# A change to a kernel

A Trainium2 kernel in raw Bass for eight cores. Each change is traced through the code before it is run; then its result is given, and at the end why.

## The inputs

From the reference program:

~~~python
kernel_name = 'mk_sandwich_d1_jaxref_1024_27425e'
def setup_inputs(seed: int = 0):
    np.random.seed(seed)
    _w = jnp.asarray
    def _L0_attn_setup():
        import jax, jax.numpy as jnp
        import numpy as np
        NUM_HEADS = 16
        WINDOW = 256
        def _sliding_window_attn(x, wq, wk, wv, wo):
            B, S, D = x.shape
            H, W = (NUM_HEADS, WINDOW)
            Dh = D // H
            nb = S // W
            def proj(w):
                y = (x @ w.T).reshape(B, nb, W, H, Dh)
                return y.transpose(0, 3, 1, 2, 4)
            q = proj(wq)
            k = proj(wk)
            v = proj(wv)
            zpad = jnp.zeros((B, H, 1, W, Dh), dtype=x.dtype)
            kpad = jnp.concatenate([zpad, k], axis=2)
            vpad = jnp.concatenate([zpad, v], axis=2)
            k2 = jnp.concatenate([kpad[:, :, :-1], kpad[:, :, 1:]], axis=3)
            v2 = jnp.concatenate([vpad[:, :, :-1], vpad[:, :, 1:]], axis=3)
            scores = jnp.einsum('bhjqd,bhjkd->bhjqk', q, k2) / jnp.sqrt(jnp.asarray(Dh, dtype=x.dtype))
            qi = jnp.arange(W)[:, None]
            ki = jnp.arange(2 * W)[None, :]
            band = (ki >= qi + 1) & (ki <= qi + W)
            kpos_ok = (jnp.arange(nb)[:, None, None] - 1) * W + ki[None] >= 0
            mask = band[None] & kpos_ok
            neg = jnp.finfo(scores.dtype).min
            scores = jnp.where(mask[None, None], scores, neg)
            attn = jax.nn.softmax(scores, axis=-1)
            out = jnp.einsum('bhjqk,bhjkd->bhjqd', attn, v2)
            out = out.transpose(0, 2, 3, 1, 4).reshape(B, S, D)
            return out @ wo.T
        key = jax.random.key(seed)
        k1, k2, k3, k4, k5 = jax.random.split(key, 5)
        B, S, D = (2, 4096, 1024)
        scale = 0.02
        return {'x': jax.random.normal(k1, (B, S, D), dtype=jnp.float32), 'wq': jax.random.normal(k2, (D, D), dtype=jnp.float32) * scale, 'wk': jax.random.normal(k3, (D, D), dtype=jnp.float32) * scale, 'wv': jax.random.normal(k4, (D, D), dtype=jnp.float32) * scale, 'wo': jax.random.normal(k5, (D, D), dtype=jnp.float32) * scale}
    _L0_attn_in = _L0_attn_setup()
    def _L0_ffn_setup():
        import jax, jax.numpy as jnp
        import numpy as np
        INPUT_SIZE = 1024
        OUTPUT_SIZE = 1024
        key = jax.random.key(seed)
        kx, kt, kp, ktn, kpn = jax.random.split(key, 5)
        x = jax.random.normal(kx, (8, 2048, INPUT_SIZE), dtype=jnp.float32)
        theta = jax.random.normal(kt, (INPUT_SIZE, OUTPUT_SIZE), dtype=jnp.float32) * 0.02
        phi = jax.random.normal(kp, (INPUT_SIZE, OUTPUT_SIZE), dtype=jnp.float32) * 0.02
        theta_noise = jax.random.normal(ktn, (INPUT_SIZE, OUTPUT_SIZE), dtype=jnp.float32) * 0.01
        phi_noise = jax.random.normal(kpn, (INPUT_SIZE, OUTPUT_SIZE), dtype=jnp.float32) * 0.01
        return {'x': x, 'theta': theta, 'phi': phi, 'theta_noise': theta_noise, 'phi_noise': phi_noise}
    _L0_ffn_in = _L0_ffn_setup()
    _d = {
        "L0_attn_x": _L0_attn_in["x"],
        "L0_attn_wq": _L0_attn_in["wq"],
        "L0_attn_wk": _L0_attn_in["wk"],
        "L0_attn_wv": _L0_attn_in["wv"],
        "L0_attn_wo": _L0_attn_in["wo"],
        "L0_ffn_theta": _L0_ffn_in["theta"],
        "L0_ffn_phi": _L0_ffn_in["phi"],
        "L0_ffn_theta_noise": _L0_ffn_in["theta_noise"],
        "L0_ffn_phi_noise": _L0_ffn_in["phi_noise"],
    }
    _x0 = _d["L0_attn_x"]
    _d["L0_attn_x"] = jax.random.normal(jax.random.fold_in(jax.random.key(seed), 1), (16, 2048, 1024), dtype=_x0.dtype)
    del _x0
    return _d
~~~

## The kernel

This version passes the check below. Parts that the changes do not touch are left out, as marked.

~~~python
import contextlib
import numpy as np
import ml_dtypes
import concourse.bass as bass
import concourse.mybir as mybir
from concourse.bass_utils import run_bass_kernel_spmd
F32 = mybir.dt.float32
BF16 = mybir.dt.bfloat16
AF = mybir.ActivationFunctionType
ALU = mybir.AluOpType
AX = mybir.AxisListType
D = 1024
DH = 64
W = 256
KC = 8
# ... lines 16 to 23 left out
class Prog:
# ... lines 25 to 28 left out
    def wait(self, *toks):
        for tok in toks:
            if tok is None:
                continue
            ctr, val = tok
            if self.seen.get(ctr, 0) < val:
                self.seen[ctr] = val
                self.ops.append((None, ctr.sem, val))
    def do(self, fn):
        self.ops.append((fn, None, 0))
    def inc(self, fn):
        self.ctr.v += 1
        self.ops.append((fn, self.ctr.sem, 1))
        return (self.ctr, self.ctr.v)
# ... lines 43 to 46 left out
    def turn(self, ctr, out, in_):
# ... lines 48 to 50 left out
    def emit(self, eng):
        for fn, sem, n in self.ops:
            if fn is None:
                eng.wait_ge(sem, n)
            elif sem is None:
# ... lines 56 to 58 left out
def build_nc(seqs=2, nblk=8):
    NB = seqs * nblk
# ... lines 61 to 64 left out
    w_d = [nc.dram_tensor(n, [D, D], F32, kind="ExternalInput").ap()
           for n in ["wkT", "wqT", "wvT", "woT"]]
    tr_d = [[nc.dram_tensor(n, [D, D], F32, kind="ExternalInput").ap() for n in p]
# ... lines 68 to 72 left out
    trig_d = nc.dram_tensor("trig", [2, 2, 128, KC * D], BF16).ap()
    sums_d = nc.dram_tensor("sums", [2, 2, 128, 8192], BF16).ap()
    with contextlib.ExitStack() as ctx:
        E = ctx.enter_context
        wreg = [E(nc.sbuf_tensor(f"wreg{i}", [128, 16384], BF16)) for i in range(4)]
        x_sb = E(nc.sbuf_tensor("x_sb", [128, 2048], F32))
        xth = E(nc.sbuf_tensor("xth", [128, 2048], BF16))
        xtl = E(nc.sbuf_tensor("xtl", [128, 2048], BF16))
        q_sb = E(nc.sbuf_tensor("q_sb", [128, 2048], F32))
        k_sb = E(nc.sbuf_tensor("k_sb", [128, 4096], F32))
        v_sb = E(nc.sbuf_tensor("v_sb", [128, 4096], F32))
        p_sb = E(nc.sbuf_tensor("p_sb", [128, 1536], F32))
        pt_sb = E(nc.sbuf_tensor("pt_sb", [128, 1536], F32))
        aoh = E(nc.sbuf_tensor("aoh", [128, 2048], BF16))
        aol = E(nc.sbuf_tensor("aol", [128, 2048], BF16))
        o_sb = E(nc.sbuf_tensor("o_sb", [128, 1024], F32))
        r_sb = E(nc.sbuf_tensor("r_sb", [128, 2048], F32))
        xnh = E(nc.sbuf_tensor("xnh", [128, 2048], BF16))
        mask = E(nc.sbuf_tensor("mask_s", [128, 256], F32))
        eye = E(nc.sbuf_tensor("eye_s", [128, 128], F32))
# ... lines 93 to 99 stand in the diff
        c_const = new("d_const")
        c_x = [new(f"d_x{i}") for i in range(2)]
        c_xt = [new(f"d_xt{i}") for i in range(2)]
        c_w = [new(f"d_w{i}") for i in range(6)]
# ... lines 104 to 108 left out
        c_cs = [new(f"d_cs{i}") for i in range(2)]
        c_res = [new(f"d_res{i}") for i in range(2)]
        c_y = [new(f"d_y{i}") for i in range(2)]
        c_ws = [new(f"d_ws{i}") for i in range(2)]
# ... lines 113 to 127 stand in the diff
                r0 = blk * W + tt * 128
                tok["x", tt] = sp.dma(c_x[tt], x_sb[:, tt * 1024:(tt + 1) * 1024], src[r0:r0 + 128, :])
        load_x(x_d, 0)
        sp.dma(c_const, cst[:], cst_d)
        sp.dma(c_const, eye[:], eye_d)
        t_const = sp.dma(c_const, mask[:], mask_d)
        ac.wait(t_const)
        ac.inc(lambda e: e.activation(stats[:, 220:221], eye[:, 0:1], AF.Copy))
        def ln_stats(src, base, i, waits):
            dv.wait(*waits)
            for h in range(2):
                o = base + i * 12 + h * 6
                t = dv.inc(lambda e, o=o, h=h: e.bn_stats(
                    stats[:, o:o + 6], src[:, h * 512:(h + 1) * 512]))
            return t
        def ln_rstd(base, n, t):
# ... lines 144 to 152 left out
            po.wait(t, t_const)
# ... lines 154 to 161 left out
        def ln_x(split=True):
# ... lines 163 to 170 left out
            def high(i):
                hi = xnh[:, i * 1024:(i + 1) * 1024]
                ac.wait(*tok["xn", i], tok.get("xt_done"))
                tok["xn", i] = (ac.inc(lambda e: e.activation(hi, halves[i], AF.Copy)),)
            def low(i):
                hi = xnh[:, i * 1024:(i + 1) * 1024]
                lo = x_sb[:].bitcast(BF16)[:, i * 2048:i * 2048 + 1024]
                th = tok["xn", i][0]
                dv.wait(th)
                tl = dv.inc(lambda e: e.scalar_tensor_tensor(
                    lo, halves[i], 1.0, hi, op0=ALU.mult, op1=ALU.subtract))
                tok["xn", i] = (th, tl)
            parts = [lambda: stat(0), lambda: stat(1), rstd, lambda: app(0), lambda: app(1)]
# ... lines 184 to 188 left out
        def xt_fill(f, waits):
            dsth, dstl = xts[0]
            b = TB[f % 2]
            pe.wait(*tok["xn", 0], *tok["xn", 1], t_const, *bfree[b])
            t = None
            for i in range(4):
                kc, tt = 2 * f + i // 2, i % 2
                t = pe.inc(lambda e, i=i, kc=kc, tt=tt, b=b: e.transpose(
                    bank[b][:, i * 128:(i + 1) * 128],
                    x_sb[:, tt * 1024 + kc * 128:tt * 1024 + (kc + 1) * 128], eye[:]))
            dh = dsth[:, f * 512:(f + 1) * 512]
            dl = dstl[:, f * 512:(f + 1) * 512]
            ac.wait(t, *waits)
            th = ac.inc(lambda e, b=b: e.activation(dh, bank[b][:], AF.Copy))
            dv.wait(th, *waits)
            tl = dv.inc(lambda e, b=b: e.scalar_tensor_tensor(
                dl, bank[b][:], 1.0, dh, op0=ALU.mult, op1=ALU.subtract))
            bfree[b] = (tl,)
            tok["xt", 0, f] = (th, tl)
            tok["xt_pe"] = t
# ... lines 209 to 216 left out
        def xt_first():
            dsth, dstl = xts[0]
            done = [None] * 4
# ... lines 220 to 226 left out
            for f in range(4):
                dh, dl = dsth[:, f * 512:(f + 1) * 512], dstl[:, f * 512:(f + 1) * 512]
                ac.wait(done[f])
                th = ac.inc(lambda e, f=f, dh=dh: e.activation(dh, bank[4 + f][:], AF.Copy))
                dv.wait(th)
                tl = dv.inc(lambda e, f=f, dh=dh, dl=dl: e.scalar_tensor_tensor(
                    dl, bank[4 + f][:], 1.0, dh, op0=ALU.mult, op1=ALU.subtract))
                bfree[4 + f] = (tl,)
                tok["xt", 0, f] = (th, tl)
            tok["xt_pe"] = done[3]
        def xt_rows(par, waits):
            xlo = x_sb[:].bitcast(BF16)
            sp.wait(*waits, *tok["xn", 0], *tok["xn", 1])
            for tt in range(2):
                for dst, src in zip(xts[par], (xnh[:, tt * 1024:(tt + 1) * 1024],
                                               xlo[:, tt * 2048:tt * 2048 + 1024])):
                    out = dst.rearrange("p (k t) -> p k t", t=256)[:, :, tt * 128:(tt + 1) * 128]
                    t = sp.turn(c_xt[par], out, src)
            for f in range(4):
                tok["xt", par, f] = (t,)
            tok["xt_done"] = t
# ... lines 248 to 277 stand in the diff
                sc = 1.0
# ... lines 279 to 347 stand in the diff
                t = ln_stats(o_sb[:], LN_O, 0, [te])
                st["t"] = ln_rstd(LN_O, 1, t)
            def app():
                tn = ln_apply(o_sb[:], o_sb[:], LN_O, 0, st["t"])
                r = r_sb[:, tt * 1024:(tt + 1) * 1024]
                po.wait(tn, tok["r"])
                ta = po.inc(lambda e: e.tensor_tensor(r, r, o_sb[:], ALU.add))
                tok["o_free"] = ta
                r0 = g * W + tt * 128
                sp.wait(ta)
                tok["x2"] = sp.dma(c_x2, x2_d[r0:r0 + 128, :], r)
            return [stat, app]
        def tiles(g, qs):
            return (range(2 - qs, 3) if g % nblk == 0 else range(3))
        def unit(e, qs):
            return (2 * e + qs) * 384
        def scores(g, hp, qs):
# ... lines 365 to 372 stand in the diff
            if not j0 and g % 2 == 1:
                pieces.append((0, 384, 0, qs * 128))
            else:
                if not j0:
                    pieces.append((0, k0, (g - 1) % 2, qs * 128))
                pieces.append((max(k0, c0), 384, g % 2, max(k0, c0) - k0))
            t = None
            for n, (a, b, buf, tk) in enumerate(pieces):
                for e2 in range(2):
                    lq = q_sb[64 * e2:64 * e2 + 64, hp * 256 + qs * 128:hp * 256 + qs * 128 + 128]
                    o = hp * 512 + buf * 256 + tk
                    rk = k_sb[64 * e2:64 * e2 + 64, o:o + b - a]
                    t = pe.inc(lambda e, sb=sbk[e2], a=a, b=b, lq=lq, rk=rk: e.matmul(
                        bank[sb][:, a:b], lq, rk, start=True, stop=True))
# ... lines 387 to 391 left out
            for e2 in range(2):
                pu = p_sb[:, unit(e2, qs) + c0:unit(e2, qs) + c1]
                sc = bank[sbk[e2]][:, c0:c1]
# ... lines 395 to 403 left out
                ac.wait(tm, tok.get(("t", qs)))
# ... lines 405 to 410 left out
            po.wait(texp, tr)
# ... lines 412 to 415 left out
        def transposes(g, hp, qs):
            ps = tiles(g, qs)
            c0 = ps[0] * 128
            for e2 in range(2):
                u = unit(e2, qs)
                b = TB[e2]
                pe.wait(tok["p", e2, qs], *bfree[b])
                t = None
                for p in ps:
                    t = pe.inc(lambda e, p=p, u=u, b=b: e.transpose(
                        bank[b][:, p * 128:(p + 1) * 128], p_sb[:, u + p * 128:u + (p + 1) * 128], eye[:]))
                tok["t", qs] = t
                dst, src = pt_sb[:, u + c0:u + 384], bank[b][:, c0:384]
                if e2 == 0:
                    ac.wait(t, tok.get("av_last"))
                    te = ac.inc(lambda e, dst=dst, src=src: e.activation(dst, src, AF.Copy))
                else:
                    dv.wait(t, tok.get("av_last"))
                    te = dv.inc(lambda e, dst=dst, src=src: e.tensor_copy(dst, src))
                bfree[b] = (te,)
# ... lines 436 to 442 stand in the diff
            t = None
            both = (0, 256)
            plan = [(cv, 256, 768, both), (cv + 1024, 640, 768, (128, 256))]
            if not j0:
                plan = [(pv + 1024, 128, 640, both), plan[0], (pv, 0, 128, (0, 128)), plan[1]]
            for n, (vo, a, z, (q0, q1)) in enumerate(plan):
                for e2 in range(2):
                    lv = v_sb[:, vo + (2 * hp + e2) * DH:vo + (2 * hp + e2 + 1) * DH]
                    base = e2 * 768
                    if q1 - q0 == 256:
                        rp = pt_sb[:, base + a:base + z].rearrange("p (a b) -> p a b", b=256)[:, :, 0:128]
                        out = bank[b][64 * e2:64 * e2 + 64, h0:h0 + 256].rearrange("p (a b) -> p a b", b=128)
                    else:
                        rp = pt_sb[:, base + a:base + z]
                        out = bank[b][64 * e2:64 * e2 + 64, h0 + q0:h0 + q1]
                    t = pe.inc(lambda e, lv=lv, rp=rp, out=out, s=(n == 0), z2=(n == len(plan) - 1):
# ... lines 459 to 479 stand in the diff
            tok["wl", which, c] = sp.dma(ctr, stage.rearrange("p (a d) -> p a d", d=D), src)
        def tile_load(which, kc, stage, ctr):
            src = w_d[which][kc * 128:(kc + 1) * 128, :]
            tok["wl", which, kc // 2] = tok["wlt", kc] = sp.dma(ctr, stage, src)
        def tile_hi(which, kc, stage, waits=()):
            dh = wreg[which][:, kc * 1024:(kc + 1) * 1024]
            ac.wait(*waits)
            th = ac.inc(lambda e: e.activation(dh, stage, AF.Copy))
            tok["wh", which, kc // 2] = tok["wth", which, kc] = th
        def tile_lo(which, kc, stage):
            dh = wreg[which][:, kc * 1024:(kc + 1) * 1024]
            dl = wreg[which][:, 8192 + kc * 1024:8192 + (kc + 1) * 1024]
            th = tok["wth", which, kc]
            dv.wait(th)
            tl = dv.inc(lambda e: e.scalar_tensor_tensor(
                dl, stage, 1.0, dh, op0=ALU.mult, op1=ALU.subtract))
            tok["wt2", which, kc] = tok["wc", which, kc // 2] = tok["w", which] = (th, tl)
        def weight_hi(which, c, stage, waits=()):
            dh = wreg[which][:, c * 2048:(c + 1) * 2048]
            ac.wait(tok["wl", which, c], *waits)
            tok["wh", which, c] = ac.inc(lambda e: e.activation(dh, stage, AF.Copy))
        def weight_lo(which, c, stage, waits=()):
            dh = wreg[which][:, c * 2048:(c + 1) * 2048]
            dl = wreg[which][:, 8192 + c * 2048:8192 + (c + 1) * 2048]
            th = tok["wh", which, c]
            dv.wait(tok["wl", which, c], th, *waits)
            tl = dv.inc(lambda e: e.scalar_tensor_tensor(
                dl, stage, 1.0, dh, op0=ALU.mult, op1=ALU.subtract))
            tok["wc", which, c] = tok["w", which] = (th, tl)
        def weight_pair(which, c, stage, waits=()):
            weight_hi(which, c, stage, waits)
            weight_lo(which, c, stage, waits)
        def first_kq(which):
            t = [None] * 8
            for kc in range(KC):
                th, tl = tok.get(("wt2", which, kc), tok["wc", which, kc // 2])
                xh = xth[:, kc * 256:(kc + 1) * 256]
                xl = xtl[:, kc * 256:(kc + 1) * 256]
                for lows in range(2):
                    pe.wait(*((tl,) if lows else (th, *tok["xt", 0, kc // 2])))
                    for m in range(8):
                        if kc == 0 and lows == 0:
                            pe.wait(*bfree[m])
                        terms = three(wh(which, kc, m * 128, 128), wl(which, kc, m * 128, 128), xh, xl)
                        for i in ((2,) if lows else (0, 1)):
                            a, r = terms[i]
                            f = lambda e, m=m, a=a, r=r, s=(kc == 0 and i == 0), z=(kc == 7 and i == 2): \
                                e.matmul(bank[m][:, 0:256], a, r, start=s, stop=z)
                            if kc == 7 and i == 2:
                                t[m] = pe.inc(f)
# ... lines 530 to 536 stand in the diff
            a, b = r_sb[:, 0:1024], r_sb[:, 1024:2048]
            return [lambda: trig_load(which, kc, c0, a, b), lambda: None, lambda: None,
                    lambda: trig_sum(which, a, b), lambda: trig_sin(which, a, b),
                    lambda: (trig_high(b), quarter_sums(a, b, 0)),
# ... lines 541 to 543 left out
        def trig_load(which, kc, c0, a, b):
            sp.wait(tok.get("x2"), tok.get("trig_free"), tok.get("wo_stage"))
            for n, dst in enumerate((a, b)):
                for i in range(2):
                    r0 = (kc + 4 * i) * 128
                    src = tr_d[which][n][r0:r0 + 128, :].rearrange("p (j c) -> p j c", j=2)[:, :, c0:c0 + 256]
# ... lines 550 to 558 left out
        def trig_sin(which, a, b):
            ac.wait(tok["trig_sum"], t_const)
# ... lines 561 to 565 left out
        def quarter_sums(a, b, n):
            q = lambda v, i, w=1: v[:, i * 256:(i + w) * 256]
            dv.wait(tok["trig_sin"], tok.get("quarters"))
# ... lines 569 to 578 left out
        def trig_high(v):
            ac.wait(tok["trig_sin"], tok.get("quarters"), tok.get("o_free"), tok.get("trig_st"))
            tok["trig_hi"] = ac.inc(lambda e: e.activation(obf[:, 0:1024], v, AF.Copy))
        def trig_low(v):
            th = tok["trig_hi"]
            dv.wait(th)
            tok["trig_lo"] = dv.inc(lambda e: e.scalar_tensor_tensor(
                obf[:, 1024:2048], v, 1.0, obf[:, 0:1024], op0=ALU.mult, op1=ALU.subtract))
        def trig_store(which, kc, c0):
            sp.wait(tok["trig_hi"], tok["trig_lo"])
            for n in range(2):
                for i in range(2):
                    o = (kc + 4 * i) * D
                    dst = trig_d[which, n, :, o:o + D].rearrange("p (j c) -> p j c", j=2)[:, :, c0:c0 + 256]
                    src = obf[:, n * 1024 + i * 512:n * 1024 + (i + 1) * 512].rearrange("p (j c) -> p j c", j=2)
                    tok["trig_st"] = sp.dma(c_ts, dst, src)
            tok["o_free"] = tok["trig_st"]
        def sums_store(which, kc, c0):
            tok["trig_free"] = tok["trig_lo"]
            sp.wait(tok["trig_hi"], tok["trig_lo"])
            for n in range(2):
                dst = sums_d[which, n].rearrange("p (q k) -> p q k", q=4)[:, :, kc * 512 + c0:kc * 512 + c0 + 256]
                src = obf[:, n * 1024:(n + 1) * 1024].rearrange("p (q c) -> p q c", q=4)
                tok["trig_st"] = sp.dma(c_ts, dst, src)
            tok["o_free"] = tok["trig_st"]
        def load_res(g):
            sp.wait(tok.get("x2"), tok.get("trig_free"), tok.get("wo_stage"))
# ... lines 606 to 610 left out
        sq, mg = f32v[:, 4096:6144], f32v[:, 6144:8192]
        def load_trig(waits):
            sp.wait(*waits)
            for r in range(2):
                for n in range(2):
                    tok["wt", r] = sp.dma(c_cs[r], wreg[r][:, n * 8192:(n + 1) * 8192], trig_d[r, n])
        def load_resid2(b):
            sp.wait(tok.get(("y", b % 2)))
            for tt in range(2):
                r0 = b * W + tt * 128
# ... lines 621 to 662 stand in the diff
                dv.wait(te)
                t = dv.inc(lambda e: e.tensor_add(m, m, sqh))
                ac.wait(t)
                st["t"] = ac.inc(lambda e: e.activation(m, m, AF.Sqrt))
            def stat():
                dv.wait(st["t"])
                o = LN_M[tt] + nh * 6
                st["t"] = dv.inc(lambda e: e.bn_stats(stats[:, o:o + 6], m))
                if fin:
                    st["t"] = ln_rstd(LN_M[tt], 1, st["t"])
            def app():
                row = tt * 1024
                dst = res[b % 2][:, row:row + 1024]
                both = mg[:, row:row + 1024]
                r0 = b * W + tt * 128
                for h in (1, 0):
                    mh, rh = both[:, h * 512:(h + 1) * 512], dst[:, h * 512:(h + 1) * 512]
                    tn = ln_apply(mh, mh, LN_M[tt], 0, st["t"])
                    q = (dv, po)[h]
                    q.wait(tn, tok["res", b % 2])
                    ta = q.inc(lambda e, rh=rh, mh=mh: e.tensor_tensor(rh, rh, mh, ALU.add))
                    tok["mg", tt, h] = ta
                for h in (0, 1):
                    sp.wait(tok["mg", tt, h])
                    tok["y", b % 2] = sp.dma(c_y[b % 2], y_d[r0:r0 + 128, h * 512:(h + 1) * 512],
                                             dst[:, h * 512:(h + 1) * 512])
            return [root, stat, app] if fin else [root, stat]
# ... lines 690 to 702 left out
        def load_sums(r, waits):
            sp.wait(*waits)
            for n in range(2):
                tok["ws", r] = sp.dma(c_ws[r], sums[r][n], sums_d[r, n])
        def rows_parts(b):
# ... lines 708 to 719 left out
            def diff(out, i0, i1, op, *waits):
                dv.wait(*waits)
# ... lines 722 to 728 left out
            def high(key, dst, src, *waits):
                ac.wait(*waits)
                st["h", key] = ac.inc(lambda e: e.activation(dst, src, AF.Copy))
            def low(key, dst, src, hi, *waits):
                dv.wait(st["h", key], *waits)
# ... lines 734 to 776 left out
        def wino(b):
            par = b % 2
            bk, st = {}, {}
            def product(r, name, xp, wp):
                first = (r, name) not in bk
                if first:
                    bk[r, name] = dense_bank()
                    pe.wait(*bfree[bk[r, name]])
# ... lines 785 to 787 left out
                pe.wait(tok["wx", par, kind, p], tok["wt", r])
# ... lines 789 to 806 left out
            def keep(r, name, n, t):
                ac.wait(t, tok.get(("hold", n)))
# ... lines 809 to 815 left out
            def square(r, tt, nh, src, t):
                dst = part(r, tt, nh)
                ac.wait(t, tok.get(("mg", tt, nh)))
                te = ac.inc(lambda e: e.activation(dst, src, AF.Square))
# ... lines 820 to 822 left out
            def total(r, name, n, tt, nh, t):
                dst, src = part(r, tt, nh), bank[bk[r, name]]
                dv.wait(t, st["keep", n], tok.get(("mg", tt, nh)))
                te = dv.inc(lambda e: e.tensor_tensor(dst, src[:], hold[n], ALU.add))
# ... lines 827 to 862 left out
        def run(steps, n):
            for _ in range(min(n, len(steps))):
                steps.pop(0)()
# ... lines 866 to 869 left out
        for kc, ctr in ((0, c_w[0]), (1, c_w[5])):
# ... lines 871 to 877 left out
        for kc in range(2):
# ... lines 879 to 888 left out
        if NB > 1:
            for f in ln_x(False):
                f()
        st_o = [(r_sb[:], c_w[4]), (v_sb[:, 2048:4096], c_w[5])]
        for c in range(2):
            weight_load(3, c, *st_o[c])
        for c in range(4):
# ... lines 896 to 913 stand in the diff
            return ([lambda: wo_tile(k0, False)]
                    + [lambda k=k: (wo_tile(k, True), wo_tile(k + 1, False)) for k in range(k0, k0 + 3)]
                    + [lambda: wo_tile(k0 + 3, True)])
        later += [lambda: None] * 5 + wo_parts(0)
        later += [lambda c=c: weight_load(3, c, *st_o[c % 2], tok["wc", 3, c - 2]) for c in (2, 3)]
        later += [lambda: None] * 4 + wo_parts(4)
        pend, done = [], 5
# ... lines 921 to 982 stand in the diff
                    elif g + 2 == NB:
                        load_x(x2_d, 0, [*gone, tok["x2"]])
                    elif NB > 1:
                        load_x(x2_d, 1, [*gone, tok["x2"]])
                if s == 2 and g > 0:
                    chunks = range((g - 1) * 16 // (NB - 2), min(g * 16 // (NB - 2), 16))
                    for i in chunks:
                        later += trig_chunk(i)
                    done = 5 if len(chunks) < 2 else 6
                if s == done:
                    while later:
                        later.pop(0)()
                    load_res(g)
                if s == (2 if last else done) and NB > 1:
                    later += ln_x()
                if s == 7 and g == NB - 2:
                    load_trig([tok["trig_st"], tok["kq", 0, g + 1, 7], tok["kq", 1, g + 1, 7]])
                if s == 1 and last:
                    sp.wait(tok["v", g, 1])
                    load_resid2(0)
                if s == 6 and last:
                    while later:
                        later.pop(0)()
# ... lines 1006 to 1014 stand in the diff
        load_sums(0, [tok["o_pe", NB - 1]])
# ... lines 1016 to 1032 stand in the diff
            for n, f in enumerate(wino(b)):
                f()
                if later:
                    later.pop(0)()
                if n > 0:
                    run(rows, 1)
        while later:
            later.pop(0)()
        sp.wait(tok["y", 0], tok.get(("y", 1)))
# ... lines 1042 to 1103 left out
~~~

## The check

Each version is built for the chip and then run in the instruction-level simulator with its race detector on. The run must end, and the outputs must be finite and agree with the reference within bounds. A version can fail by a data race, a semaphore race, a deadlock, NaN or inf, wrong values, a read of memory that it has not written, or a refusal by the build. The simulator fills memory that was never written with NaN and refuses most reads of bytes that still belong to an earlier tile.

## Change 1, to the kernel above

~~~diff
--- before.py
+++ after.py
@@ -93,7 +93,7 @@
         cst = E(nc.sbuf_tensor("cst_s", [128, 8], F32))
         stats = E(nc.sbuf_tensor("stats", [128, 224], F32))
         bank = [E(nc.psum_tensor(f"pb{i}", [128, 512], F32)) for i in range(8)]
-        DB, SB, TB, AB = (0, 1), (2, 3, 4), (5, 6), 7
+        SB, TB, AB = (2, 3, 4, 5), (6, 7), 7
         def new(name):
             return Ctr(E(nc.semaphore(name)))
         pe, dv, ac, po, sp = (Prog(new(n)) for n in ["s_pe", "s_dv", "s_ac", "s_po", "s_sp"])
@@ -113,15 +113,37 @@
         c_xw = [new(f"d_xw{i}") for i in range(4)]
         tok = {}
         bfree = {b: () for b in range(8)}
-        turn = {"d": 0, "s": 0, "banks": DB, "staged": True}
+        turn = {"d": 0, "h": 0, "staged": True}
         def wh(r, kc, c0, n):
             return wreg[r][:, kc * 1024 + c0:kc * 1024 + c0 + n]
         def wl(r, kc, c0, n):
             return wreg[r][:, 8192 + kc * 1024 + c0:8192 + kc * 1024 + c0 + n]
         def dense_bank():
-            b = turn["banks"][turn["d"] % len(turn["banks"])]
+            b = turn["d"] % 8
             turn["d"] += 1
             return b
+        def small_bank():
+            turn["h"] ^= 1
+            return turn["h"], bank[turn["h"]][:, 0:256]
+        def unit_steps(waits, pairs, done):
+            st = {}
+            def step(half):
+                if half == 0:
+                    st["b"] = small_bank()
+                    pe.wait(*waits(), *bfree[st["b"][0]])
+                key, out = st["b"]
+                t = None
+                for i in range(12 * half, 12 * half + 12):
+                    toks, a, r = pairs[i]
+                    pe.wait(*toks())
+                    f = lambda e, a=a, r=r, i=i: e.matmul(out, a, r, start=(i == 0), stop=(i == 23))
+                    if i == 23:
+                        t = pe.inc(f)
+                    else:
+                        pe.do(f)
+                if half == 1:
+                    bfree[key] = (done(out, t),)
+            return [lambda: step(0), lambda: step(1)]
         def load_x(src, blk, waits=()):
             sp.wait(*waits)
             for tt in range(2):
@@ -248,30 +270,14 @@
         def three(hi_a, lo_a, hi_b, lo_b):
             return [(hi_a, hi_b), (hi_a, lo_b), (lo_a, hi_b)]
         def kq_steps(g, m, which):
-            st = {}
-            def step(half):
-                if half == 0:
-                    st["b"] = dense_bank()
-                    pe.wait(*tok["w", which], *bfree[st["b"]])
-                b = st["b"]
-                t = None
-                for kc in range(4 * half, 4 * half + 4):
-                    pe.wait(*tok["xt", 0, kc // 2])
-                    xh = xth[:, kc * 256:(kc + 1) * 256]
-                    xl = xtl[:, kc * 256:(kc + 1) * 256]
-                    for i, (a, r) in enumerate(three(wh(which, kc, m * 128, 128),
-                                                     wl(which, kc, m * 128, 128), xh, xl)):
-                        f = lambda e, a=a, r=r, s=(kc == 0 and i == 0), z=(kc == 7 and i == 2): \
-                            e.matmul(bank[b][:, 0:256], a, r, start=s, stop=z)
-                        if kc == 7 and i == 2:
-                            t = pe.inc(f)
-                        else:
-                            pe.do(f)
-                if half == 1:
-                    kq_out(g, m, which, b, t)
-            return [lambda: step(0), lambda: step(1)]
-        def kq_out(g, m, which, b, t):
-            ac.wait(t, tok.get(("s", g - 1, m)))
+            pairs = []
+            for kc in range(KC):
+                xh, xl = (v[:, kc * 256:(kc + 1) * 256] for v in (xth, xtl))
+                pairs += [(lambda kc=kc: tok["xt", 0, kc // 2], a, r) for a, r in three(
+                    wh(which, kc, m * 128, 128), wl(which, kc, m * 128, 128), xh, xl)]
+            return unit_steps(lambda: tok["w", which], pairs, lambda out, t: kq_out(g, m, which, out, t))
+        def kq_out(g, m, which, src, t):
+            ac.wait(t, tok.get(("s", g - 1, m)), tok.get(("aside", g - 1)) if which == 0 and m < 2 else None)
             if which == 0:
                 o = m * 512 + (g % 2) * 256
                 dst = k_sb[:, o:o + 256]
@@ -279,69 +285,45 @@
             else:
                 dst = q_sb[:, m * 256:(m + 1) * 256]
                 sc = 0.125
-            te = ac.inc(lambda e: e.activation(dst, bank[b][:, 0:256], AF.Copy, scale=sc))
-            bfree[b] = (te,)
+            te = ac.inc(lambda e: e.activation(dst, src, AF.Copy, scale=sc))
             tok["kq", which, g, m] = te
+            return te
+        def tok_pairs(hi, lo, which, tt, n4, toks):
+            pairs = []
+            for kc in range(KC):
+                c = kc * 256 + tt * 128
+                pairs += [(lambda kc=kc: toks(kc), a, r) for a, r in three(
+                    hi[:, c:c + 128], lo[:, c:c + 128], wh(which, kc, n4 * 256, 256),
+                    wl(which, kc, n4 * 256, 256))]
+            return pairs
         def v_steps(g, nh):
-            st = {}
-            def step(k2):
-                if k2 == 0:
-                    st["b"] = (dense_bank(), dense_bank())
-                    pe.wait(*tok["w", 2], *bfree[st["b"][0]], *bfree[st["b"][1]])
-                pe.wait(*tok["xt", 0, k2])
-                last = [None, None]
-                for kc in (2 * k2, 2 * k2 + 1):
-                    for tt in range(2):
-                        b = st["b"][tt]
-                        xh = xth[:, kc * 256 + tt * 128:kc * 256 + (tt + 1) * 128]
-                        xl = xtl[:, kc * 256 + tt * 128:kc * 256 + (tt + 1) * 128]
-                        for i, (a, r) in enumerate(three(xh, xl, wh(2, kc, nh * 512, 512),
-                                                         wl(2, kc, nh * 512, 512))):
-                            f = lambda e, a=a, r=r, b=b, s=(kc == 0 and i == 0), \
-                                z=(kc == 7 and i == 2): e.matmul(bank[b][:], a, r, start=s, stop=z)
-                            if i == 2:
-                                last[tt] = pe.inc(f)
-                            else:
-                                pe.do(f)
-                tok["v_pe", k2] = last[1]
-                if k2 == 3:
-                    for tt in range(2):
-                        b = st["b"][tt]
-                        dst = v_sb[:, (g % 2) * 2048 + tt * 1024 + nh * 512:
-                                   (g % 2) * 2048 + tt * 1024 + (nh + 1) * 512]
-                        dv.wait(last[tt], tok.get(("av", g - 1, 4 * nh + 3)), tok.get("wo_hi"))
-                        te = dv.inc(lambda e, b=b, dst=dst: e.tensor_copy(dst, bank[b][:]))
-                        bfree[b] = (te,)
-                        tok["v", g, nh] = te
-            return [lambda k2=k2: step(k2) for k2 in range(4)]
-        def o_steps(g, tt, nh):
-            st = {}
-            def step(third):
-                if third == 0:
-                    st["b"] = dense_bank()
-                    pe.wait(*tok["w", 3], *tok["ao", g], *bfree[st["b"]])
-                b = st["b"]
-                pairs = []
-                for kc in range(KC):
-                    ah = aoh[:, kc * 256 + tt * 128:kc * 256 + (tt + 1) * 128]
-                    al = aol[:, kc * 256 + tt * 128:kc * 256 + (tt + 1) * 128]
-                    pairs += three(ah, al, wh(3, kc, nh * 512, 512), wl(3, kc, nh * 512, 512))
-                t = None
-                for i in range(8 * third, 8 * third + 8):
-                    a, r = pairs[i]
-                    f = lambda e, a=a, r=r, i=i: e.matmul(bank[b][:], a, r, start=(i == 0), stop=(i == 23))
-                    if i == 23:
-                        t = pe.inc(f)
-                    else:
-                        pe.do(f)
-                if third == 2:
-                    tok["o_pe", g] = t
-                    ac.wait(t, tok.get("o_free"))
-                    te = ac.inc(lambda e: e.activation(o_sb[:, nh * 512:(nh + 1) * 512], bank[b][:], AF.Copy))
-                    bfree[b] = (te,)
-                    if nh == 1:
-                        later.extend(ln_o(g, tt, te))
-            return [lambda k=k: step(k) for k in range(3)]
+            def done(tt, n4, out, t):
+                o = (g % 2) * 2048 + tt * 1024 + n4 * 256
+                ac.wait(t, tok.get(("av", g - 1, 4 * nh + 3)), *tok.get("wo_st", ()))
+                te = ac.inc(lambda e: e.activation(v_sb[:, o:o + 256], out, AF.Copy))
+                tok["v", g, nh], tok["v_pe"] = te, t
+                return te
+            steps = []
+            for tt in range(2):
+                for n4 in (2 * nh, 2 * nh + 1):
+                    steps += unit_steps(lambda: tok["w", 2],
+                                        tok_pairs(xth, xtl, 2, tt, n4, lambda kc: tok["xt", 0, kc // 2]),
+                                        lambda out, t, tt=tt, n4=n4: done(tt, n4, out, t))
+            return steps
+        def o_steps(g, tt):
+            def done(n4, out, t):
+                tok["o_pe", g] = t
+                ac.wait(t, tok.get("o_free"))
+                te = ac.inc(lambda e: e.activation(o_sb[:, n4 * 256:(n4 + 1) * 256], out, AF.Copy))
+                if n4 == 3:
+                    later.extend(ln_o(g, tt, te))
+                return te
+            steps = []
+            for n4 in range(4):
+                steps += unit_steps(lambda: (*tok["w", 3], *tok["ao", g], tok["aside", g]),
+                                    tok_pairs(aoh, aol, 3, tt, n4, lambda kc: ()),
+                                    lambda out, t, n4=n4: done(n4, out, t))
+            return steps
         def ln_o(g, tt, te):
             st = {"t": te}
             def stat():
@@ -365,8 +347,7 @@
             j0 = g % nblk == 0
             ps = tiles(g, qs)
             c0, c1 = ps[0] * 128, 384
-            sbk = [SB[(turn["s"] + e2) % 3] for e2 in range(2)]
-            turn["s"] += 2
+            sbk = SB[2 * qs:2 * qs + 2]
             pe.wait(tok["kq", 0, g, hp], tok["kq", 1, g, hp], *bfree[sbk[0]], *bfree[sbk[1]])
             pieces = []
             k0 = 256 - qs * 128
@@ -436,7 +417,7 @@
                 tok["pt", e2, qs] = te
         def attend(g, hp):
             j0 = g % nblk == 0
-            b, h0 = AB, (hp % 2) * 256
+            b, h0 = AB, 0
             pe.wait(*(tok["pt", e2, qs] for e2 in range(2) for qs in range(2)))
             pe.wait(tok["v", g, hp // 4], *bfree[b])
             pv, cv = ((g - 1) % 2) * 2048, (g % 2) * 2048
@@ -459,21 +440,29 @@
                                e.matmul(out, lv, rp, start=s, stop=z2))
             tok["av", g, hp] = t
             tok["av_last"] = t
-            if hp == 0:
-                return None
-            if hp == 1:
-                return lambda: attend_out(g, aoh[:, 0:512], aol[:, 0:512], bank[b][:])
-            cols = slice(hp * 256, (hp + 1) * 256)
-            return lambda: attend_out(g, aoh[:, cols], aol[:, cols], bank[b][:, h0:h0 + 256])
-        def attend_out(g, dh, dl, av):
+            if hp < 2:
+                o = ((g + 1) % 2) * 256
+                cols = slice(hp * 256, (hp + 1) * 256)
+                th, tl = (k_sb[:, m * 512 + o:m * 512 + o + 256].bitcast(BF16)[:, cols] for m in range(2))
+                attend_out(g, th, tl, bank[b][:, 0:256], tok["s", g, 1])
+            else:
+                cols = slice(hp * 256, (hp + 1) * 256)
+                attend_out(g, aoh[:, cols], aol[:, cols], bank[b][:, 0:256], tok.get(("o_pe", g - 1)))
+        def attend_out(g, dh, dl, av, gone):
             t = tok["av_last"]
-            ac.wait(t, tok.get(("o_pe", g - 1)))
+            ac.wait(t, gone)
             th = ac.inc(lambda e: e.activation(dh, av, AF.Copy))
-            dv.wait(t, th, tok.get(("o_pe", g - 1)))
+            dv.wait(t, th)
             tl = dv.inc(lambda e: e.scalar_tensor_tensor(
                 dl, av, 1.0, dh, op0=ALU.mult, op1=ALU.subtract))
             bfree[AB] = (th, tl)
             tok["ao", g] = (th, tl)
+        def from_aside(g):
+            o = ((g + 1) % 2) * 256
+            po.wait(*tok["ao", g], tok.get(("o_pe", g - 1)))
+            for m, dst in enumerate((aoh, aol)):
+                src = k_sb[:, m * 512 + o:m * 512 + o + 256].bitcast(BF16)
+                tok["aside", g] = po.inc(lambda e, dst=dst, src=src: e.tensor_copy(dst[:, 0:512], src))
         def weight_load(which, c, stage, ctr, waits=()):
             src = w_d[which][c * 256:(c + 1) * 256, :].rearrange("(a p) d -> p a d", p=128)
             sp.wait(*waits)
@@ -530,7 +519,7 @@
                             else:
                                 pe.do(f)
             for m in range(8):
-                kq_out(0, m, which, m, t[m])
+                bfree[m] = (kq_out(0, m, which, bank[m][:, 0:256], t[m]),)
         obf = o_sb[:].bitcast(BF16)
         def trig_chunk(i):
             which, kc, c0 = i // 8, i % 8 // 2, i % 2 * 256
@@ -621,42 +610,23 @@
                 tok["res", b % 2] = sp.dma(c_res[b % 2], res[b % 2][:, tt * 1024:(tt + 1) * 1024],
                                            x2_d[r0:r0 + 128, :])
         def f_steps(b, tt, nh, r):
-            st = {}
             fh, fl = xts[b % 2]
-            def step(third):
-                if third == 0:
-                    st["b"] = dense_bank()
-                    pe.wait(tok["wt", r], *bfree[st["b"]])
-                bk = st["b"]
-                pairs = []
-                for kc in range(KC):
-                    ah = fh[:, kc * 256 + tt * 128:kc * 256 + (tt + 1) * 128]
-                    al = fl[:, kc * 256 + tt * 128:kc * 256 + (tt + 1) * 128]
-                    pairs += three(ah, al, wh(r, kc, nh * 512, 512), wl(r, kc, nh * 512, 512))
-                t = None
-                for i in range(8 * third, 8 * third + 8):
-                    a, rr = pairs[i]
-                    pe.wait(*tok["xt", b % 2, i // 6])
-                    f = lambda e, a=a, rr=rr, i=i: e.matmul(bank[bk][:], a, rr, start=(i == 0), stop=(i == 23))
-                    if i == 23:
-                        t = pe.inc(f)
-                    else:
-                        pe.do(f)
-                if third == 2:
+            def done(n4, out, t):
+                o = tt * 1024 + n4 * 256
+                dst = (sq if r == 0 else mg)[:, o:o + 256]
+                tok["f_pe", b % 2] = t
+                ac.wait(t, tok.get(("mg", tt, nh)))
+                te = ac.inc(lambda e: e.activation(dst, out, AF.Square))
+                if r == 1 and n4 % 2 == 1:
                     o = tt * 1024 + nh * 512
-                    dst = (sq if r == 0 else mg)[:, o:o + 512]
-                    tok["f_pe", b % 2] = t
-                    ac.wait(t, tok.get(("mg", tt, nh)))
-                    te = ac.inc(lambda e: e.activation(dst, bank[bk][:], AF.Square))
-                    bfree[bk] = (te,)
-                    if r == 1:
-                        parts = ln_m(b, tt, nh, nh == 1, dst, sq[:, o:o + 512], te)
-                        if turn["staged"]:
-                            later.extend(parts)
-                        else:
-                            for f in parts:
-                                f()
-            return [lambda k=k: step(k) for k in range(3)]
+                    later.extend(ln_m(b, tt, nh, nh == 1, mg[:, o:o + 512], sq[:, o:o + 512], te))
+                return te
+            steps = []
+            for n4 in (2 * nh, 2 * nh + 1):
+                steps += unit_steps(lambda: (tok["wt", r],),
+                                    tok_pairs(fh, fl, r, tt, n4, lambda kc: tok["xt", b % 2, kc // 2]),
+                                    lambda out, t, n4=n4: done(n4, out, t))
+            return steps
         def ln_m(b, tt, nh, fin, m, sqh, te):
             st = {}
             def root():
@@ -896,18 +866,19 @@
             weight_pair(2, c, st_a[c][0], tok["w", 1])
         first_kq(1)
         steps = v_steps(0, 0)
+        run(steps, 4)
+        scores(0, 0, 0)
         run(steps, 2)
-        scores(0, 0, 0)
-        run(steps, 1)
         scores(0, 0, 1)
-        run(steps, 1)
+        run(steps, 2)
         later = []
         def wo_tile(kc, low):
             c, h = kc // 2, kc % 2
             stage = st_o[c % 2][0][:, h * 1024:(h + 1) * 1024]
             if low:
                 tile_lo(3, kc, stage)
-                tok["wo_hi"], tok["wo_stage"] = tok["w", 3]
+                tok["wo_st"] = tok["w", 3]
+                tok["wo_stage"] = tok["w", 3][1]
             else:
                 tile_hi(3, kc, stage, [tok["wl", 3, c], *(x for i in range(4) for x in tok["wc", 2, i])])
         def wo_parts(k0):
@@ -921,62 +892,55 @@
         for g in range(NB):
             last = g == NB - 1
             for s in range(HP):
-                dense = []
                 if s == 0:
                     dense = v_steps(g, 1)
                     if g > 0:
-                        dense += o_steps(g - 1, 0, 0) + o_steps(g - 1, 0, 1)
+                        dense, rest = o_steps(g - 1, 0) + dense[:4], dense[4:] + o_steps(g - 1, 1)
+                    else:
+                        dense, rest = dense[:6], dense[6:]
                     if not last:
                         nextkq = [f for m in range(8) for w in range(2) for f in kq_steps(g + 1, m, w)]
                     else:
                         pend = ffn(0)
-                elif s == 1 and g > 0:
-                    dense = o_steps(g - 1, 1, 0) + o_steps(g - 1, 1, 1)
+                elif s == 1:
+                    dense = rest
                 elif s < 7 and not last:
-                    n = (5 if s < 5 else 6) if g == 0 else (7 if s in (2, 6) else 6)
+                    n = 7 if s in (2, 6) else 6
                     dense, nextkq = nextkq[:n], nextkq[n:]
                 elif last:
                     n = -(-len(pend) // (8 - s))
                     dense, pend = pend[:n], pend[n:]
                 else:
                     dense = v_steps(g + 1, 0)
-                def fill(f):
-                    if s == 0 and g == 0 and NB > 1:
-                        xt_fill(f, [tok.get(("v_pe", f))])
-                def nxt(qs):
-                    if s < 7:
-                        scores(g, s + 1, qs)
-                    elif not last:
-                        scores(g + 1, 0, qs)
                 def go(n):
-                    if later:
-                        later.pop(0)()
+                    for k in (n - n // 2, n // 2):
+                        if later and (k or not n):
+                            later.pop(0)()
+                        run(dense, k)
+                        n = 1
+                n = len(dense)
+                transposes(g, s, 0)
+                go(n // 4)
+                if s == 1 and g == 0 and NB > 1:
                     run(dense, n)
-                per = {4: [1, 1, 1, 1, 0], 5: [1, 1, 1, 1, 1], 6: [1, 1, 1, 1, 2],
-                       7: [1, 2, 1, 1, 2]}.get(len(dense), [2, 2, 2, 2, 2])
-                if len(dense) == 4 and s in (2, 3, 4, 5, 6):
-                    per = [1, 1, 1, 0, 1]
-                transposes(g, s, 0)
-                go(per[0])
-                fill(0)
-                nxt(0)
-                go(per[1])
+                    xt_fill(0, [tok["v_pe"]])
+                    xt_fill(1, [tok["v_pe"]])
                 transposes(g, s, 1)
-                go(per[2])
-                fill(1)
-                nxt(1)
-                go(per[3])
-                fill(2)
-                fill(3)
-                if s == 0 and g > 0:
-                    xt_rows(0, [tok["v", g, 1], tok["v_pe", 3]])
-                evict = attend(g, s)
-                if s > 1:
-                    evict()
-                go(per[4])
+                go((n + 1) // 4)
+                if s == 1 and g == 0 and NB > 1:
+                    xt_fill(2, [tok["v_pe"]])
+                    xt_fill(3, [tok["v_pe"]])
+                if s < 7 or not last:
+                    for qs in range(2):
+                        scores(*((g, s + 1) if s < 7 else (g + 1, 0)), qs)
+                go((n + 2) // 4)
+                if s == 1 and g > 0:
+                    xt_rows(0, [tok["v", g, 1], tok["v_pe"]])
+                attend(g, s)
+                go((n + 3) // 4)
                 if s == 1:
-                    evict()
-                if s == 0:
+                    from_aside(g)
+                if s == 1:
                     gone = [tok["xt_done"] if g > 0 else tok["xt_pe"]]
                     if g + 2 < NB:
                         load_x(x_d, g + 2, gone)
@@ -1006,9 +970,10 @@
                     next_rows(0)
         load_sums(1, [tok["av_last"]])
         steps = ffn(1)
-        run(steps, 3)
-        for n, f in enumerate(o_steps(NB - 1, 0, 0) + o_steps(NB - 1, 0, 1)
-                              + o_steps(NB - 1, 1, 0) + o_steps(NB - 1, 1, 1)):
+        run(steps, 4)
+        outs = o_steps(NB - 1, 0) + steps[:4] + o_steps(NB - 1, 1)
+        steps = steps[4:]
+        for f in outs:
             f()
             if later:
                 later.pop(0)()
@@ -1016,17 +981,15 @@
         while later:
             run(steps, 1)
             later.pop(0)()
-        turn["banks"] = DB + SB[:2]
         tok["wino", 0] = tok["wino", 1] = tok["o_pe", NB - 1]
         tok["s_rows"], tok["a_rows"] = (tok["x2"], tok["o_free"]), tok["xt_done"]
         rows = rows_parts(2)
-        run(steps, len(steps) - 17)
+        run(steps, len(steps) - 22)
         while steps:
             run(steps, 1)
             run(rows, 1)
             if later:
                 later.pop(0)()
-        turn["banks"] = tuple(range(8))
         for b in range(2, NB):
             load_resid2(b)
             rows = rows_parts(b + 1) if b + 1 < NB else []
~~~

### Trace

1. The diff in order:
- Bank roles: SB=(2,3,4,5), TB=(6,7), AB=7. The small units use banks 0 and 1.
- `small_bank` and `unit_steps` are added: 24 matmuls into 256 columns, in two halves.
- `kq_steps`, `v_steps`, `o_steps` and `f_steps` are rebuilt on them. The V eviction moves from DVE to ACT.
- `scores` takes a fixed bank pair per `qs`.
- `attend` puts head pairs 0 and 1 aside in `k_sb`. `from_aside` copies them to `aoh`/`aol` on Pool.
- `wo_hi` becomes `wo_st`.
- The main loop has new step counts. `xt_fill`, `xt_rows` and `load_x` move to s=1.
- The tail has new counts and loses `turn["banks"]`.

2. Can bank 7 be hit by both users? `transposes` with e2=1 does `pe.wait(tok["p", e2, qs], *bfree[b])` and sets `bfree[7]=(te,)`. `attend` waits `*bfree[b]`, and `attend_out` sets `bfree[AB] = (th, tl)`. Emission in one s is transposes 0, transposes 1, attend, then the next s. Each writer sees the last reader's token under key 7. Inside `attend_out` DVE waits `th`, so ACT and DVE never read the bank together. `xt_fill(1)` and `xt_fill(3)` also take bank 7 through `bfree`. The n=0 plan entry covers columns 0:256 on both 64-partition halves with start=True, so the written bits are cleared. Ordered.

3. Can two open units take the same small bank? The toggle gives 1,0,1,0. A unit takes its bank in step 0 and frees it in step 1. The only hazard is other units running between those halves. The kq slices for s=2..6 are 7,6,6,6,7 = 32 = 8·2·2 steps, all from one list. A cut unit therefore resumes before any other unit starts. v(0,1) is cut at 6, which is even. For g>0 the cuts are 8+4 and 4+8. In the tail, `run(steps, 4)` and `steps[:4]` are whole units. No overlap.

4. Are all dense steps emitted? The `go` arguments n//4, (n+1)//4, (n+2)//4, (n+3)//4 give 1,1,2,2 for 6; 1,2,2,2 for 7; 2,2,2,2 for 8; 3,3,3,3 for 12. For n=2 at g=0, s=1, `run(dense, n)` empties the list before `xt_fill`. `go(0)` only pops a `later`. Every step is issued.

5. The aside buffer for g is `k_sb` columns m*512+((g+1)%2)*256, m=0,1: the K of block g-1 for head pairs 0 and 1. Its readers are scores(g,0) and scores(g,1). At s=0 both calls of scores(g,1,·) come before `attend(g, 0)`, so `tok["s", g, 1]` exists and ACT waits on it. The lines that set it are left out; its existing use in `kq_out` is as completion of those score reads. DVE waits only `t, th`, yet `th` follows ACT's wait. Sizes: 256 fp32 words are 512 bf16 values, two head pairs of 256. `from_aside` waits `*tok["ao", g]`, whose counter values cover head pair 0 too.

6. Who overwrites the aside? `kq_out(g+1, m<2, 0)` waits `tok.get(("aside", g - 1))` with its own g, so aside(g). The kq steps begin at s=2, after `from_aside` at s=1. In the last block no kq follows, but `load_sums(1, [tok["av_last"]])` may land in `k_sb`; its placement is left out. Is Pool's read ordered before it? The scores code waits on Pool with `po.wait(texp, tr)`, and transposes wait `tok["p", ...]`. If that token is Pool's, as the wait suggests, its later counter values imply the aside copy finished, and av_last follows. Pool touches SBUF only, which the Trainium skill's GPSIMD page permits.

7. `aoh[:,0:512]` is overwritten by Pool after `tok.get(("o_pe", g - 1))`. At s=1 all 12 `rest` steps precede `from_aside`, so this is the last unit's token. `attend_out` for hp≥2 evaluates the same token at s=2. `o_steps` waits both `ao` and `aside`.

8. kq emission against `tok.get(("s", g, m))`, where an unset token would be silent. s=4 covers steps 13..18, m=4 K finishing; scores(g,4) was emitted at s=3. s=5 ends at step 24. s=6 runs 25..31: `go(1)` and `go(2)` give 25,26,27 (m=6, scored at s=5), then scores(g,7), then 28..31 (m=7). No token is missed.

9. V on ACT: `v_sb` for (g+1,0) waits av(g,3), emitted at s=3, before s=7. (g,1) waits av(g-1,7). Parity 1 was the wo stage, read by ACT and DVE; `*tok.get("wo_st", ())` carries both tokens, and the list is flushed at s=5 before v(1,0) at s=7. Could v(0,0) on ACT overtake a DVE read of a stage? The PE waits `tok["w", 2]`, hi and lo, and ACT waits the PE, so w2's stages are finished.

10. xt reuse: `xt_rows` at s=1 comes after nine of twelve steps, the four V steps among them. `tok["v_pe"]` is thus the last V unit, and PE matmuls complete in order by the Trainium skill's tensor engine page. `load_x` follows with xt_done, or with xt_pe at g=0. `ln_x` comes at s≥2.

11. `o_sb`: unit n4=0 of tt=1 must wait for app of tt=0. `ln_o(tt0)` joins `later` at step 8 of s=0; stat pops in the third go and app in the fourth. The first tt=1 eviction is step 6 of s=1. A few leftover `ln_x` parts still fit before it. The trig chunks are appended at s=2, behind `ln_o`.

12. FFN: the add in `root` waits the second unit's `te`, which covers the first on ACT. Squares wait `tok["mg", tt, nh]`. The tail has 32-8=24 steps, about one of which goes while `later` empties, leaving 22 for rows, against 17 before. More rows fit, not fewer. Wino then takes all eight banks through `bfree`.

13. Deadlock: every wait names a token already emitted, so emission order is itself a feasible schedule. The token shapes agree: tuples are starred, singles are not, and None is accepted.

14. No fault follows from the printed lines. The riskiest new access is the aside in `k_sb`, closed by `tok["s", g, 1]` before the write and by `("aside", g - 1)` in `kq_out` after Pool's read. What remains uncertain is the hidden placement of `sums` and `rows`. The forecast is a pass.

Verdict before the run: it passes the check (chance of passing: 82 in 100).

### Result

The version passed the check. It also gave the right result on a Trainium2 chip.

## Why change 1 passed

A near version failed with a data race:

~~~text
RaceCondition: Single-core race (core 0)
WRITE(o_sb) without proper synchronization with prior op READ(o_sb) which is DVE instruction #189, but this WRITE is only synchronized with DVE instructions through #187.
Prior Instruction I-21864 : DVE BNStats out=[dt.float32@stats_set+64:[[224, 128], [1, 6]]] in=[dt.float32@o_sb_set:[[1024, 128], [1, 512]]]  update:S[s_dv]++1
Current Instruction I-27050 : ACT Activation out=[dt.float32@o_sb_set:[[1024, 128], [1, 256]]] in=[dt.float32@pb1_set:[[512, 128], [1, 256]], 0, 1, 0] func=ActivationFunctionType.Copy  update:S[s_ac]++1
~~~

From that version to this one:

~~~diff
--- before.py
+++ after.py
@@ -895,6 +895,8 @@
                 if s == 0:
                     dense = v_steps(g, 1)
-                    outs = o_steps(g - 1, 0) + o_steps(g - 1, 1) if g > 0 else []
-                    dense, outs = (dense + outs[:4], outs[4:]) if g > 0 else (dense[:6], dense[6:])
+                    if g > 0:
+                        dense, rest = o_steps(g - 1, 0) + dense[:4], dense[4:] + o_steps(g - 1, 1)
+                    else:
+                        dense, rest = dense[:6], dense[6:]
                     if not last:
                         nextkq = [f for m in range(8) for w in range(2) for f in kq_steps(g + 1, m, w)]
@@ -902,5 +904,5 @@
                         pend = ffn(0)
                 elif s == 1:
-                    dense = outs
+                    dense = rest
                 elif s < 7 and not last:
                     n = 7 if s in (2, 6) else 6
@@ -933,5 +935,5 @@
                         scores(*((g, s + 1) if s < 7 else (g + 1, 0)), qs)
                 go((n + 2) // 4)
-                if s == 0 and g > 0:
+                if s == 1 and g > 0:
                     xt_rows(0, [tok["v", g, 1], tok["v_pe"]])
                 attend(g, s)
@@ -939,5 +941,5 @@
                 if s == 1:
                     from_aside(g)
-                if s == (0 if g > 0 else 1):
+                if s == 1:
                     gone = [tok["xt_done"] if g > 0 else tok["xt_pe"]]
                     if g + 2 < NB:
@@ -970,5 +972,7 @@
         steps = ffn(1)
         run(steps, 4)
-        for f in o_steps(NB - 1, 0) + o_steps(NB - 1, 1):
+        outs = o_steps(NB - 1, 0) + steps[:4] + o_steps(NB - 1, 1)
+        steps = steps[4:]
+        for f in outs:
             f()
             if later:
~~~

The easiest place to break is `o_sb`, one buffer that both row halves of the output projection share. Besides its own matmul, the ACT eviction waits only `tok.get("o_free")`, evaluated when the step is emitted. That token is renewed by `app`, which runs from `later` after `stat`. So `app` of tt=0 must be popped before the first tt=1 eviction is emitted.

The near version put four `o_steps` of tt=0 in s=0 and twelve in s=1. Step 4 of s=1 appended `ln_o`. The second `go(3)` could then pop `stat` and run step 6, the first tt=1 eviction, while `app` was still queued. The message fits: a DVE BNStats reads 512 columns of `o_sb` as #189, and an ACT Copy of 256 columns from `pb1` is ordered only through #187. The message gives no block.

Here `o_steps(g - 1, 0) + dense[:4]` finishes tt=0 at step 8 of s=0. With an empty queue, `stat` pops in the third go and `app` in the fourth, and four V steps open s=1 before tt=1. The tail's `steps[:4]` puts four steps, each followed by a pop, between the two halves. The rule, that a wait covers only a token already renewed at emission, comes from the code; the message confirms the missing order.

The trace in hindsight. Step 11 decided it: it set `app` of tt=0 against the first tt=1 eviction and counted step 8 of s=0 and step 6 of s=1 correctly. Step 14 ranked the `k_sb` aside as riskiest, while the near run points to `o_sb`. Step 11 did not carry its count to the tail, where `steps[:4]` adds the slack. Steps 5, 6 and 11 leaned on left-out lines for the score token, the Pool token, the placement of `sums` and the length of `ln_x`. "About one of which goes" in step 12 was a guess. The simulator pass settles these for the checker, and the chip gave the right result too.

To carry over. When steps are regrouped around a deferred queue, count the pops between the step that queues a buffer's reader and the next emitted write of that buffer, in the main loop and in the tail, because the wait takes whatever token stands at emission.
